# A change to a kernel

A Trainium2 kernel in raw Bass. Each change is traced through the code before it is run; then its result is given, and at the end why.

## The inputs

From the reference program:

~~~python
kernel_name = 'mk_gnn_resnorm_d4_gnn_r8_2c1adf'
~~~

The reference program's inputs, by name, type and shape:

~~~text
x: float32 [6250, 128]
src: int32 [106250]
dst: int32 [106250]
edge_attr_128: float32 [106250, 128]
edge_type_4: int32 [106250]
edge_weight: float32 [106250]
L0_gnn_u: float32 [64, 128]
L0_gnn_W1a: float32 [256, 256]
L0_gnn_b1a: float32 [256]
L0_gnn_W1b: float32 [256, 128]
L0_gnn_b1b: float32 [128]
L0_gnn_W2a: float32 [384, 256]
L0_gnn_b2a: float32 [256]
L0_gnn_W2b: float32 [256, 128]
L0_gnn_b2b: float32 [128]
L1_gnn_W: float32 [128, 128]
L1_gnn_b: float32 [128]
L1_gnn_Wr: float32 [128, 128]
L1_gnn_br: float32 [128]
L1_gnn_gamma: float32 [128]
L1_gnn_beta: float32 [128]
L2_gnn_W: float32 [128, 128]
L2_gnn_b: float32 [128]
L3_gnn_W1: float32 [4, 128, 128]
L3_gnn_root1: float32 [128, 128]
L3_gnn_b1: float32 [128]
L3_gnn_W2: float32 [4, 128, 128]
L3_gnn_root2: float32 [128, 128]
L3_gnn_b2: float32 [128]
~~~

## The kernel

This version passes the check below. Parts that the changes do not touch are left out, as marked.

~~~python
from contextlib import ExitStack
import numpy as np
import concourse.bass as bass
from concourse import mybir
P = 128
N = 6250
E = 106250
F = 128
HID = 256
RELS = 4
U = 4
GE = U * P
SLOTS0 = 8
SLOTS = 8
HOTS = 4
EAS = 4
BASES = 8
BODY = 2 * SLOTS
ITERS = -(-E // (GE * SLOTS))
GROUPS = ITERS * SLOTS
ITERS0 = GROUPS // BODY
WIDE = GROUPS // BODY
DENSE = [q for q in range(BODY) if q % SLOTS in (0, 1, 3, 4, 5)]
SPARSE = [q for q in range(BODY) if q not in DENSE]
D, S = len(DENSE), len(SPARSE)
AW = 36
A_OFF = (0, 2, 10, 18)
A_WIDE = (12, 18, 18, 18)
# ... lines 29 to 31 left out
WIN = 64
LAG = 2
CT = 5
CH = CT * P
CHUNKS = -(-N // (2 * CH)) * 2
NP = CHUNKS * CH
NT = NP // P
FRONT = NP - N
WINDOWS = -(-NP // WIN)
SUB = CH // 2
BT = 2
BLK = BT * P
BLKS = NP // BLK
PAIRS = GROUPS // 2
PU = 2 * U
PAIR_WIN = 72
ACC = NP + PAIR_WIN
PRIME_BANK = 2
SLACK = 2
PER_BLOCK = BLK * E / N / GE
PLAN = 1 + SLACK - FRONT * E / N / GE
LIMIT = [min(GROUPS, int(PER_BLOCK * (k + 1) + PLAN)) for k in range(BLKS)]
RING = 4
LATE, LATE_HOTS, LATE_BANKS, LATE_LAG, NODE_LAG = 6, 4, 3, 2, 3
PRIME_PAIR = 4
EPS = 1e-5
A_AT = [NT * sum(A_WIDE[:u]) for u in range(U + 1)]
A_BANKS = ((0, 13), (13, 26), (26, 38), (38, 50))
A_CODES, A_STAGES = 2, 2
# ... lines 61 to 66 stand in the diff
I32 = mybir.dt.int32
U32 = mybir.dt.uint32
ALU = mybir.AluOpType
ACT = mybir.ActivationFunctionType
AX_X = mybir.AxisListType.X
def gnn(nc, x_rows, x_cols, src, dst, first, etype, eweight, ea_cols, W1a, b1a, b2b, biases, weights, out):
    with ExitStack() as ctx:
        def sb(name, shape, dt=F32):
            return ctx.enter_context(nc.sbuf_tensor(name, shape, dt))
        def sem(name):
            return ctx.enter_context(nc.semaphore(name))
        def sems(name, n):
            return [sem(f"{name}{i}") for i in range(n)]
        tables = [nc.dram_tensor("table_pre", [NP, HID], F32).ap(),
                  nc.dram_tensor("table_gcn", [NP, F], F32).ap(),
# ... lines 82 to 87 left out
        acc = sb("acc", [P, 3, ACC])
        rest = acc[:, 1, 0:NP]
        X = sb("X", [P, NT, F])
# ... lines 91 to 100 left out
        ident = sb("ident", [P, P])
# ... lines 102 to 105 left out
        ones = sb("ones", [P, P])
        mid = sb("mid", [P, U])
        inv_nt = sb("inv_nt", [P, NT])
        rs_nt = sb("rs_nt", [P, NT])
        mean_row = sb("mean_row", [P, F])
# ... lines 111 to 116 left out
        w_gcn, w_res, w_mean = (weight(1280 + i * F, 1, F)[:, 0, :] for i in range(3))
        w_rel = [weight(1664 + i * RELS * F, RELS, F) for i in range(2)]
        w_root = [weight(2688 + i * F, 1, F)[:, 0, :] for i in range(2)]
        bias = sb("bias", [P, 11])
        B1B, B2A0, B2A1, GB, GBR, GAMMA, BETA, MB, RB1, RB2, U0 = range(11)
# ... lines 122 to 124 left out
        stat = sb("stat", [P, 32])
        MINL, MAXL, SLOW, FAST, STEP, WOFF, EPSC, NMEAN, SSQ, VAR, RSTD, SCALE, SHIFT, WMIN, WMAX, WNEG, RNDS, STDB, WMAXP, WNEGP, UNTIL, DEV = range(22)
# ... lines 127 to 131 left out
        bn = sb("bn", [P, 2, CT, 6])
        mv = sb("mv", [P, 2, CT, 2])
        std = sb("std", [P, 2, CT])
# ... lines 135 to 139 left out
        rstd = sb("rstd", [P, 2, CT])
        row_mean, row_half, row_var, row_std, row_rstd, row_shift = (
            sb(f"row_{x}", [P, NT]) for x in ("mean", "half", "var", "std", "rstd", "shift"))
        work = sb("work", [P, 12800])
        def view(at, *shape):
            size = int(np.prod(shape))
            names = "abc"[:len(shape)]
            return work[:, at:at + size].rearrange(
                f"p ({' '.join(names)}) -> p {' '.join(names)}", **dict(zip(names, shape)))
        gat0 = view(0, SLOTS0, U, HID)
        ea = view(8192, EAS, GE)
        hot = view(10240, HOTS, U * WIN)
        hot_lo = work[:, 11264:12288].bitcast(BF16).rearrange("p (s u w) -> p s u w", s=HOTS, u=U)
        hot_hi = work[:, 12288:12288 + HOTS * U * NT // 2].bitcast(BF16).rearrange("p (s u w) -> p s u w", s=HOTS, u=U)
        gat = [view(at, U, F) for at in (0, 512, 1024, 1536, 2048, 2560)]
        late_gat = [view(at, PU, F) for at in (0, 1024, 2048, 6656, 7680, 8704)]
        late_hot = view(10240, LATE_HOTS, PU * PAIR_WIN)
        split2 = view(3840, 2, CT, F)
        x_flat = X[:, :, :].rearrange("p t f -> p (t f)")
        code = x_flat[:, 0:A_CODES * A_AT[U] // 2].bitcast(BF16).rearrange("p (s c) -> p s c", s=A_CODES)
        stage = x_flat[:, 3300:3300 + A_STAGES * NT * AW // 2].bitcast(FP16).rearrange("p (s c) -> p s c", s=A_STAGES)
        iota_h = x_flat[:, 5100:5568].bitcast(FP16)
        codef = x_flat[:, 5568:5568 + TILES]
# ... lines 163 to 169 stand in the diff
        homes = [(t, at + i * SPLIT) for t, at, n in homes for i in range(n)]
        plane, x3, x3_runs = acc[:, 2, :], [], []
        taken = 0
        for k in range(CHUNKS):
# ... lines 174 to 187 left out
        b_rows = view(3840, BT, F)
        b_xT = view(4096, BLK)
        b_u = view(4352, BLK)
        b_v = view(4608, BLK)
        b_w = view(4864, BLK)
        b_mean = view(5120, BLK)
# ... lines 194 to 199 stand in the diff
        xT0 = view(5120, 4, CH)
        pre_rows = view(0, 4, CT, HID)
        xb = view(8960, 2, CH)
        tsum = view(10240, 2, CT, F)
        rows = view(11520, 2, CT, F)
        ratio = view(8960, 2, CH)
        staging_d = view(10240, TILES).bitcast(I32)
# ... lines 207 to 213 stand in the diff
        s_acc, s_sources = sem("s_acc"), sem("s_sources")
        s_rounds = sem("s_rounds")
        gate = sem("gate")
        gathered = sems("gathered", SLOTS)
        hot_ready, seg_done, accumulated = sem("hot_ready"), sem("seg_done"), sem("accumulated")
        slow_hot, slow_seg, slow_added = sem("slow_hot"), sem("slow_seg"), sem("slow_added")
        setup_step = sem("setup_step")
        pass_done, acc_zero, cleared = sem("pass_done"), sem("acc_zero"), sem("cleared")
        table_stored = [sems(f"table{p}_stored", (4, 2, 1, 1, 1)[p]) for p in range(5)]
        STORED = [None, 16 * CHUNKS // 2, 16 * CHUNKS, 16 * BLKS, 16 * BLKS]
        ea_ready = sems("ea_ready", EAS)
        code_ready, a_filled, a_taken = sem("code_ready"), sem("a_filled"), sem("a_taken")
        a_stored, x_ready = sems("a_stored", A_STAGES), sems("x_ready", 2)
        wide_gathered = sems("wide_gathered", S)
        wide_hot, wide_seg, wide_added = sem("wide_hot"), sem("wide_seg"), sem("wide_added")
# ... lines 229 to 235 stand in the diff
            for k in range(CHUNKS):
                body(k, k % 2, k == CHUNKS - 1)
        def blocks(eng, body):
            for k in range(BLKS):
                body(k, k == BLKS - 1)
        def bcols(k):
            return bass.ds(k * BLK, BLK)
        def X_rows(k):
            return X[:, bass.ds(k * BT, BT), :]
# ... lines 245 to 263 left out
        y_done, y_added = sem("y_done"), sem("y_added")
# ... lines 265 to 284 left out
        def start_pe(pe):
            pe.sem_inc(y_done, 4)
            pe.wait_ge(s_weight, 32)
            def body(k, slot, use):
# ... lines 289 to 291 left out
                for t in range(CT):
                    mm = pe.matmul(bank[3 * s + t // 2][:, t % 2 * HID:(t % 2 + 1) * HID], xT0[:, slot, t * P:(t + 1) * P],
# ... lines 294 to 502 left out
        def load_bases(dve, it, slots=BASES):
            return nc.values_load_multi_w_load_instructions(
                basei[0:1, bass.ds(it, slots)], engines=[mybir.EngineType.DVE], min_val=0, max_val=NP)[1]
# ... lines 506 to 525 left out
        def accumulate(dve, at, n, q, ago=0):
# ... lines 527 to 708 left out
        def slow_dve(dve, p, before):
# ... lines 710 to 716 left out
            def step(it, n):
                at = load_bases(dve, it * SLOTS)
                for q in range(SLOTS + LAG):
# ... lines 720 to 724 left out
                    if q >= LAG:
                        there = acc[:, 0, bass.ds(at[q - LAG], WIN)]
                        dve.wait_ge(slow_seg, n + (q - LAG + 1 + RING))
                        dve.wait_ge(slow_added, n + (q - LAG + PRIME_BANK))
                        dve.tensor_tensor(there, there, bank[4 + q % 2][:, 0:WIN], ALU.add).then_inc(slow_added, 1)
# ... lines 730 to 737 left out
            dve.sem_inc(gate, 1)
        def slow_pe(pe, p, before):
            if p == 1:
                pe.sem_inc(slow_seg, RING)
            def step(it, r):
                n = (before * (p - 1) + r) * GROUPS + it * SLOTS
                base = (before + 1) * ((GROUPS // SLOTS0) * 16 * U)
                for q in range(SLOTS):
# ... lines 746 to 749 left out
                    for u in range(U):
                        mm = pe.matmul(bank[4 + q % 2][:, 0:WIN], gat[q % RING][:, u, :], hot[:, q % HOTS, u * WIN:(u + 1) * WIN],
                                       start=(u == 0), stop=(u == U - 1))
                    mm.then_inc(slow_seg, 1)
            with pe.If(before > 0):
                with pe.Fori(0, before) as r:
                    with pe.Fori(0, ITERS) as it:
# ... lines 757 to 771 stand in the diff
            def add(step, at, j):
                there = acc[:, 0, bass.ds(at[SPARSE[j]], WIN)]
                dve.wait_ge(wide_seg, step * S + j + 1)
                dve.wait_ge(wide_added, step * BODY + j)
                dve.tensor_tensor(there, there, bank[4 + j % 2][:, 0:WIN], ALU.add).then_inc(wide_added, 1)
# ... lines 777 to 806 stand in the diff
                n = step * S + j
                pe.wait_ge(wide_gathered[j], (step + 1) * 16 * U)
                pe.wait_ge(wide_hot, n + 1)
                if n >= 2:
                    pe.wait_ge(wide_added, step * BODY + j - 1 if j >= 2 else (step - 1) * BODY + S + j - 1)
                for u in range(U):
                    mm = pe.matmul(bank[4 + j % 2][:, 0:WIN], gat[j][:, u, :], hot[:, n % HOTS, u * WIN:(u + 1) * WIN],
                                   start=(u == 0), stop=(u == U - 1))
# ... lines 815 to 827 stand in the diff
            for it in range(WIDE):
                step = (p - 1) * WIDE + it
                dense(step, 0)
                for j in range(S):
                    node(pe, it, j)
                    if j + 1 < S:
# ... lines 834 to 841 stand in the diff
            return (p - 3) * PAIRS + -(-LIMIT[k] // 2)
        def block_added(eng, p, k):
            eng.wait_ge(wide_added if p < 3 else late_added, added_by(p, k))
# ... lines 845 to 850 left out
        def late_dve(dve, p, before, node):
# ... lines 852 to 854 left out
            for h in range(PAIRS + LATE_LAG):
# ... lines 856 to 862 left out
                if h >= LATE_LAG:
                    m = base + h - LATE_LAG
                    there = acc[:, 0, bass.ds(at[h - LATE_LAG], PAIR_WIN)]
# ... lines 866 to 868 left out
                    dve.tensor_tensor(there, there, bank[4 + m % LATE_BANKS][:, 0:PAIR_WIN], ALU.add).then_inc(late_added, 1)
                if h < PAIRS:
                    dve.wait_ge(late_ones, n + 1)
                    dve.tensor_tensor(hot3, hot3, by, ALU.mult).then_inc(late_ready, 1)
# ... lines 873 to 876 left out
        def late_pe(pe, p, before, node):
            slow_pe(pe, p, before)
            for h in range(PAIRS):
# ... lines 880 to 884 left out
                for u in range(PU):
                    mm = pe.matmul(bank[4 + n % LATE_BANKS][:, 0:PAIR_WIN], late_gat[n % LATE][:, u, :],
# ... lines 887 to 891 left out
        def clear(dve, k):
            dve.sem_inc(gate, 1)
            dve.tensor_copy(acc[:, 0, bcols(k)].rearrange("p (t c) -> p t c", t=BT),
                            zeros_b[:, :].unsqueeze(1).broadcast_to([P, BT, P])).then_inc(cleared, 1)
        def norm_stats(dve, step, k, s, tiles, x_of):
            for j in range(tiles):
                ins = dve.bn_stats(bn[:, s, j, :], x_of(j))
            ins.then_inc(step, 1)
            dve.wait_ge(step, k * 4 + 1)
            dve.sem_inc(gate, 1)
            for j in range(tiles):
                ins = dve.bn_aggr(mv[:, s, j, :], bn[:, s, j, :])
            ins.then_inc(step, 1)
        def norm_root(act, step, root, k, s, tiles):
            act.wait_ge(step, k * 4 + 2)
            act.activation(std[:, s, 0:tiles], mv[:, s, 0:tiles, 1], ACT.Sqrt, bias=stat[:, EPSC:EPSC + 1]).then_inc(root, 1)
        def norm_apply(dve, step, root, k, s, tiles, x_of, to):
            dve.wait_ge(root, k + 1)
            dve.reciprocal(rstd[:, s, 0:tiles], std[:, s, 0:tiles]).then_inc(step, 1)
            dve.wait_ge(step, k * 4 + 3)
            for j in range(tiles):
                ins = dve.tensor_scalar(to(j), x_of(j), mv[:, s, j, 0:1], rstd[:, s, j:j + 1], ALU.subtract, ALU.mult)
            ins.then_inc(step, 1)
# ... lines 915 to 1078 left out
        def node0_dve(dve):
# ... lines 1080 to 1116 left out
            def rest(k, s):
# ... lines 1118 to 1123 left out
            def body(k, s, last):
# ... lines 1125 to 1135 left out
                for t0, n, b in TILES_IN:
                    dve.tensor_tensor(tsum[:, s, t0:t0 + n, :], bank[b][:, 0:n * F].rearrange("p (t f) -> p t f", f=F),
                                      X[:, bass.ds(k * CT + t0, n), :], ALU.add).then_inc(n0_sum, 1)
                dve.wait_ge(n0_sum, k * 2 + 2)
                norm_stats(dve, n0_step, k, s, CT, lambda j: tsum[:, s, j, :])
                if later(k, 1):
                    rest(k - 1, 1 - s)
                if last:
                    applied(k, s)
                    low(k - 1)
                    rest(k, s)
                    low(k)
            dve.wait_ge(n0_deg_row, 16)
            inverse(acc[:, 2, 0:CH], ratio[:, 1, :], 0)
            biased(0, 0)
            dve.wait_ge(n0_node_deg, 16)
            inverse(node_deg[:, :], node_some[:, :], 3)
            mean_of(0, 0)
# ... lines 1154 to 1161 stand in the diff
            act.preload_act_table(ACT.Sqrt)
# ... lines 1163 to 1189 stand in the diff
                pe.wait_ge(n1_xT, k)
# ... lines 1191 to 1253 stand in the diff
            dve.wait_ge(n1_bn, BLKS)
            dve.bn_aggr(mv_y[:, :], bn_y[:, :, :].rearrange("p b c -> p (b c)")).then_inc(n1_one, 1)
            dve.wait_ge(n1_one, 1)
            dve.wait_ge(n1_one, 2)
            dve.reciprocal(stat[:, RSTD:RSTD + 1], stat[:, STDB:STDB + 1]).then_inc(n1_one, 1)
            dve.wait_ge(n1_one, 3)
            dve.tensor_tensor(stat[:, SCALE:SCALE + 1], stat[:, RSTD:RSTD + 1], bias[:, GAMMA:GAMMA + 1], ALU.mult).then_inc(n1_one, 1)
            dve.wait_ge(n1_one, 4)
            dve.tensor_tensor(stat[:, SHIFT:SHIFT + 1], mv_y[:, 0:1], stat[:, SCALE:SCALE + 1], ALU.mult).then_inc(n1_one, 1)
            dve.wait_ge(n1_one, 5)
            dve.tensor_tensor(stat[:, SHIFT:SHIFT + 1], bias[:, BETA:BETA + 1], stat[:, SHIFT:SHIFT + 1],
                              ALU.subtract).then_inc(n1_one, 1)
            def rows_stats(k):
                dve.wait_ge(m_sum, k * 2 + 2)
                dve.sem_inc(gate, 1)
                for j in range(CT):
                    t = k * CT + j
                    ins = dve.bn_stats(bn_row[:, bass.ds(t, 1), :].rearrange("p o c -> p (o c)"), x_row(t))
                ins.then_inc(m_bn, 1)
            def body(k, s, last):
                dve.wait_ge(m_turn, k + 1)
                for t0, n, b in TILES_BACK[s]:
                    x = X[:, bass.ds(k * CT + t0, n), :]
                    dve.tensor_tensor(x, bank[b][:, 0:n * F].rearrange("p (t f) -> p t f", f=F), x, ALU.add).then_inc(m_sum, 1)
# ... lines 1278 to 1298 left out
            def apply(k, s, last):
                for t in range(ON_DVE):
                    t = k * CT + t
                    ins = dve.tensor_scalar(x_row(t), x_row(t), row_mean[:, bass.ds(t, 1)], row_rstd[:, bass.ds(t, 1)],
# ... lines 1303 to 1318 left out
        def batch_norm_act(act):
# ... lines 1320 to 1322 left out
            def body(k, s, last):
# ... lines 1324 to 1326 left out
                act.activation(b_bn[:, s, :], rest[:, cols(k)], ACT.Identity, bias=stat[:, SHIFT:SHIFT + 1],
                               scale=stat[:, SCALE:SCALE + 1]).then_inc(m_u, 1)
# ... lines 1329 to 1332 left out
            def apply(k, s, last):
                for t in range(ON_DVE, CT):
                    t = k * CT + t
                    ins = act.activation(x_row(t), x_row(t), ACT.Identity, bias=row_shift[:, bass.ds(t, 1)],
                                         scale=row_rstd[:, bass.ds(t, 1)])
                ins.then_inc(m_row2, 1)
# ... lines 1339 to 1343 left out
            for k in range(CHUNKS):
                act.wait_ge(m_row, k + 1)
                split_high(act, k, X[:, k * CT:(k + 1) * CT, :]).then_inc(x3_high, 1)
# ... lines 1347 to 1349 left out
        def batch_norm_pe(pe):
            def body(k, s, last):
# ... lines 1352 to 1354 left out
                for t0, n, b in TILES_BACK[s]:
                    for j in range(n):
                        mm = pe.transpose(bank[b][:, j * P:(j + 1) * P], b_bn[:, s, (t0 + j) * P:(t0 + j + 1) * P], ident[:, :])
                mm.then_inc(m_turn, 1)
            chunks(pe, body)
        def batch_norm_sp(sp):
            def store(k, s, last):
                sp.wait_ge(m_row, k + 1)
                sp.sem_inc(gate, 1)
                sp.wait_ge(m_row2, k + 1)
                sp.sem_inc(gate, 1)
                sp.dma_start(node_rows(tables[2], k), X[:, bass.ds(k * CT, CT), :]).then_inc(table_stored[2][0], 16)
# ... lines 1367 to 1379 stand in the diff
            act.activation(rest[:, bcols(k)], bank[1][:, 0:BLK], ACT.Identity, bias=bias[:, RB1 + i:RB1 + i + 1]
                           ).then_inc(rel_emptied, 1)
            if k:
                act.wait_ge(table_stored[p][0], k * 16)
            for t in range(BT):
                act.wait_ge(rel_mm, (i * BLKS + k) * BT + t + 1)
                act.activation(b_rel[:, t, :], bank[2 + t][:, :], ACT.Copy).then_inc(rel_emptied, 1)
        def rel_rows(p, k):
            return block_rows(tables[p].rearrange("(n r) f -> n (r f)", r=RELS), k)
        def rel_sp(sp, p, i):
            def store(k, last):
                sp.wait_ge(rel_emptied, (i * BLKS + k) * 3 + 3)
                sp.sem_inc(gate, 1)
                sp.dma_start(rel_rows(p, k), b_rel).then_inc(table_stored[p][0], 16)
# ... lines 1394 to 1497 stand in the diff
                rel_act(act, 4, 1, k)
            blocks(act, block)
        def node3_pe(pe, k):
            rel_pe(pe, 1, k)
# ... lines 1502 to 1507 left out
        n4_u = sem("n4_u")
        out_stored = sem("out_stored")
        def node4_sum(dve, k):
            block_added(dve, 4, k)
            if k:
                dve.wait_ge(n2_turn2, BLKS + k)
            dve.tensor_tensor(b_xT, acc[:, 0, bcols(k)], rest[:, bcols(k)], ALU.add).then_inc(n4_u, 1)
# ... lines 1515 to 1530 stand in the diff
        def node4_pe_at(pe, g):
            for k in due(g, 1):
                node4_turn(pe, k)
        def node4_dve_at(dve, g):
            for k in due(g, 3):
                node4_apply(dve, k)
            for k in due(g, 2):
                node4_stats(dve, k)
            for k in due(g, 0):
# ... lines 1540 to 1549 stand in the diff
            sp.wait_ge(out_stored, 16 * BLKS)
        @block.sync
        def _(sp):
            start_sp(sp)
# ... lines 1554 to 1561 left out
        @block.gpsimd
# ... lines 1563 to 1582 left out
            node4_act(act)
        @block.tensor
        def _(pe):
            start_pe(pe)
# ... lines 1587 to 1595 stand in the diff
        def _(dve):
            start_dve_votes(dve)
            start_dve_rows(dve)
            start_dve_edges(dve)
# ... lines 1600 to 1608 stand in the diff
    import concourse.bacc as bacc
    from concourse.bass_utils import run_bass_kernel_spmd
    def tiles(a, mode, **kw):
        return np.pad(np.asarray(a), (0, EP - E), mode, **kw).reshape(TILES, P).T
    def by_partition(a):
        return a.reshape(-1, P, a.shape[-1]).transpose(1, 0, 2).reshape(P, -1)
    x = np.pad(np.asarray(x), ((FRONT, 0), (0, 0)))
    src_tiles = tiles(src, "constant", constant_values=-1)
# ... lines 1617 to 1643 left out
~~~

## The check

Each version is built for the chip and then run in the instruction-level simulator with its race detector on. The run must end, and the outputs must be finite and agree with the reference within bounds. A version can fail by a data race, a semaphore race, a deadlock, NaN or inf, wrong values, a read of memory that it has not written, or a refusal by the build. The simulator fills memory that was never written with NaN and refuses most reads of bytes that still belong to an earlier tile. The race detector takes semaphore waits and drains, with what follows from them, as order. Queue order serves between TensorE's matmuls and transposes, except in the row-tile case below; on another engine it does not order a compute instruction's write after an earlier compute instruction's read, whatever the distance. It also counts as data races, when nothing orders them, two engines on one PSUM bank and 32-partition quadrant, reads included; two matmuls from different row tiles of one tiling mode into one bank and quadrant; and two Pool instructions in which different Q7 cores both read or both write the same 16 partitions, the cores being counted from each operand's start partition. A wait on an engine's compute instruction covers its earlier compute instructions. Most reads of SBUF or PSUM bytes last written under another tensor's name are refused, padding included.

## Change 1, to the kernel above

~~~diff
--- before.py
+++ after.py
@@ -61,6 +61,8 @@
 A_PARTS = ((0, 9, 0), (9, 17, 1), (17, 25, 2), (25, 34, 0), (34, 42, 1), (42, 50, 2))
 A_RING = (9, 8, 8)
 SPLITS = 3
+UNITS = [[k for k in range(BLKS) if it * BODY < LIMIT[k] <= (it + 1) * BODY] for it in range(WIDE)]
+UNIT = 3 * BT
 F32 = mybir.dt.float32
 BF16 = mybir.dt.bfloat16
 FP16 = mybir.dt.float16
@@ -163,7 +165,6 @@
         a_at = (6656, 8276, 11264)
         a_ring = [work[:, at:at + n * D * AW // 2].bitcast(FP16).rearrange("p (d c) -> p d c", d=D)
                   for at, n in zip(a_at, A_RING)]
-        d_sum = view(9716, D, AW)
         SPLIT = SPLITS * F // 2
         homes = [(src_lo, 0, 4), (src_hi, 0, 4), (work, 3072, 4), (w1a[:, :, :].rearrange("p c n -> p (c n)"), 0, 2), (b1a_row, 0, 1),
                  (more, 0, 2)]
@@ -194,6 +195,9 @@
         b_sum = view(5376, BT, F)
         b_rel = view(5632, BT, RELS * F)
         b_bn = view(6912, 2, CH)
+        b1_xT, b1_u, b1_v, b1_w, b1_mean = (view(3840 + i * 2 * BLK, 2, BLK) for i in range(5))
+        u_z, u_min = view(3840, UNIT, F), view(4608, UNIT, F)
+        u_xT = view(5376, BLK)
         aggT = view(3840, 2, CH)
         xT = view(5120, 2, CH)
         h2T = view(6400, 2, 2 * CH)
@@ -207,7 +211,7 @@
         staging_c = view(11072, GROUPS).bitcast(I32)
         bank = [ctx.enter_context(nc.psum_tensor(f"bank{i}", [P, 512], F32)) for i in range(8)]
         A_BANKS_AT = (6, 7)
-        D_BANK = 6
+        D_BANKS = (6, 7)
         s_idx, s_idx2, s_param, s_weight = sem("s_idx"), sem("s_idx2"), sem("s_param"), sem("s_weight")
         s_const, s_ident, s_prep, s_vote, s_all = sem("s_const"), sem("s_ident"), sem("s_prep"), sem("s_vote"), sem("s_all")
         s_codes = sem("s_codes")
@@ -229,7 +233,7 @@
         late_gathered = sems("late_gathered", LATE)
         late_ones, late_ready, late_seg, late_added = sem("late_ones"), sem("late_ready"), sem("late_seg"), sem("late_added")
         a_ready, a_used = sems("a_ready", 3), sem("a_used")
-        d_taken, s_mean = sem("d_taken"), sem("s_mean")
+        s_mean = sem("s_mean")
         pre_done, pre_added, relu_done = sem("pre_done"), sem("pre_added"), sem("relu_done")
         block = ctx.enter_context(nc.Block())
         def chunks(eng, body):
@@ -757,15 +761,13 @@
                         step(it, r)
             pe.wait_ge(slow_added, before * (p * GROUPS) + PRIME_BANK)
             pe.sem_inc(gate, 1)
-        WIDE_BLOCKS = [[k for k in range(BLKS) if it * BODY < LIMIT[k] <= (it + 1) * BODY] for it in range(WIDE)]
-        def ready(it, i):
-            return WIDE_BLOCKS[it - 1][i:i + 1] if it else []
         def due(g, delay):
             return [k for k in range(BLKS) if -(-LIMIT[k] // 2) - 1 + delay == g]
-        def wide_dve(dve, p, before, node, finish):
+        def wide_dve(dve, p, before, node):
             slow_dve(dve, p, before)
-            def hot_of(step, it, j):
-                n = step * S + j
+            start = (p - 1) * WIDE
+            def hot_of(n):
+                it, j = divmod(n - start * S, S)
                 if n >= HOTS:
                     dve.wait_ge(wide_seg, n - HOTS + 1)
                 one_hot_of(dve, it * BODY + SPARSE[j], hot[:, n % HOTS, :]).then_inc(wide_hot, 1)
@@ -777,30 +779,30 @@
             def add_dense(step, at, i):
                 there = acc[:, 0, bass.ds(at[DENSE[i]], AW)]
                 dve.wait_ge(wide_added, step * BODY + (S + i))
-                dve.scalar_tensor_tensor(there, d_sum[:, i, :], stat[:, FAST:FAST + 1], there, ALU.mult, ALU.add
-                                         ).then_inc(wide_added, 1)
+                dve.scalar_tensor_tensor(there, bank[D_BANKS[step % 2]][:, i * AW:(i + 1) * AW], stat[:, FAST:FAST + 1], there,
+                                         ALU.mult, ALU.add).then_inc(wide_added, 1)
+            for j in range(HOTS):
+                hot_of(start * S + j)
+            following = load_bases(dve, 0) + load_bases(dve, BASES)
             for it in range(WIDE):
-                step = (p - 1) * WIDE + it
-                at = load_bases(dve, it * BODY) + load_bases(dve, it * BODY + BASES)
-                for j in range(HOTS):
-                    hot_of(step, it, j)
+                step = start + it
+                at, following = following, ()
                 for j in range(S):
                     node(dve, it, j)
-                    if j == S - 2:
-                        dve.wait_ge(a_used, (step + 1) * len(A_PARTS))
-                        dve.tensor_copy(d_sum, bank[D_BANK][:, 0:D * AW].rearrange("p (d w) -> p d w", w=AW)
-                                        ).then_inc(d_taken, 1)
                     add(step, at, j)
-                    if j + HOTS < S:
-                        hot_of(step, it, j + HOTS)
+                    if it + 1 < WIDE or j + HOTS < S:
+                        hot_of(step * S + j + HOTS)
+                    if it + 1 < WIDE and j in LOAD_AT:
+                        following = following + load_bases(dve, (it + 1) * BODY + len(following))
                 node(dve, it, S)
-                dve.wait_ge(d_taken, step + 1)
+                dve.wait_ge(a_used, (step + 1) * len(A_PARTS))
                 for i in range(D):
                     add_dense(step, at, i)
                 dve.wait_ge(wide_added, (step + 1) * BODY)
-            for k in WIDE_BLOCKS[-1]:
-                finish(dve, k)
-        def wide_pe(pe, p, before, node, finish):
+            for j in range(S + 1):
+                node(dve, WIDE, j)
+        LOAD_AT = (0, 3)
+        def wide_pe(pe, p, before, node):
             slow_pe(pe, p, before)
             pe.wait_ge(x3_low, p * CHUNKS)
             def segment(step, j):
@@ -815,13 +817,13 @@
                 mm.then_inc(wide_seg, 1)
             def dense(step, i):
                 lo, hi, slot = A_PARTS[i]
-                if i == 0 and step:
-                    pe.wait_ge(d_taken, step)
+                if i == 0 and step >= 2:
+                    pe.wait_ge(wide_added, (step - 1) * BODY)
                 pe.wait_ge(a_ready[slot], (step * 2 + (i // 3 + 1)) * 16)
                 for t in range(lo, hi):
                     moving = a_ring[slot][:, :, 0:(hi - lo) * AW].rearrange("p d (h w) -> p d h w", w=AW)[:, :, t - lo, :]
                     for c in range(SPLITS):
-                        mm = pe.matmul(bank[D_BANK][:, 0:D * AW].rearrange("p (d w) -> p d w", w=AW),
+                        mm = pe.matmul(bank[D_BANKS[step % 2]][:, 0:D * AW].rearrange("p (d w) -> p d w", w=AW),
                                        x3[t][:, c * F:(c + 1) * F], moving, start=(t == 0 and c == 0),
                                        stop=(t == NT - 1 and c == SPLITS - 1))
                 mm.then_inc(a_used, 1)
@@ -834,8 +836,8 @@
                         dense(step, j + 1)
                     segment(step, j)
                 node(pe, it, S)
-            for k in WIDE_BLOCKS[-1]:
-                finish(pe, k)
+            for j in range(S + 1):
+                node(pe, WIDE, j)
         def added_by(p, k):
             if p < 3:
                 return (p - 1) * WIDE * BODY + -(-LIMIT[k] // BODY) * BODY
@@ -1154,8 +1156,8 @@
             dve.wait_ge(n0_dsc, 2)
             dve.reciprocal(dsc[:, :], dtmp[:, :]).then_inc(n0_dsc, 1)
             chunks(dve, body)
-        (n1_row, n1_turn, n1_xT, n1_res, n1_rs, n1_mean, n1_mm, n1_relu, n1_y, n1_bn, n1_one, n1_bc, n1_root) = (
-            sem(f"n1_{x}") for x in ("row", "turn", "xT", "res", "rs", "mean", "mm", "relu", "y", "bn", "one", "bc", "root"))
+        (n1_row, n1_turn, n1_xT, n1_res, n1_rs, n1_mean, n1_mm, n1_relu, n1_y, n1_bn, n1_one, n1_bc, n1_root, n1_u) = (
+            sem(f"n1_{x}") for x in ("row", "turn", "xT", "res", "rs", "mean", "mm", "relu", "y", "bn", "one", "bc", "root", "u"))
         def node1_act(act):
             act.wait_ge(n0_step, CHUNKS * 4)
             act.wait_ge(n0_inv_nt, 16)
@@ -1163,27 +1165,36 @@
             act.activation(rs_nt[:, :], inv_nt[:, :], ACT.Sqrt).then_inc(n1_root, 1)
             act.wait_ge(n1_root, 1)
             def spread(k):
-                if k:
-                    act.wait_ge(n1_bc, k)
+                if k >= 2:
+                    act.wait_ge(n1_bc, k - 1)
                 for j in range(BT):
-                    ins = act.activation(b_w[:, j * P:(j + 1) * P], ident[:, :], ACT.Copy, scale=rs_nt[:, k * BT + j:k * BT + j + 1])
+                    ins = act.activation(b1_w[:, k % 2, j * P:(j + 1) * P], ident[:, :], ACT.Copy,
+                                         scale=rs_nt[:, k * BT + j:k * BT + j + 1])
                 ins.then_inc(n1_rs, 1)
+            def residual(k):
+                act.wait_ge(n1_turn, k + 1)
+                if k >= 2:
+                    act.wait_ge(n1_res, k - 1)
+                act.activation(b1_xT[:, k % 2, :], bank[0][:, 0:BLK], ACT.Copy).then_inc(n1_xT, 1)
+                act.wait_ge(n1_res, k + 1)
+                if k >= 2:
+                    act.wait_ge(n1_y, k - 1)
+                act.activation(b1_u[:, k % 2, :], bank[1][:, 0:BLK], ACT.Relu, bias=bias[:, GBR:GBR + 1]).then_inc(n1_u, 1)
             spread(0)
-            def block(k, last):
-                act.wait_ge(n1_turn, k + 1)
-                if k:
-                    act.wait_ge(n1_res, k)
-                act.activation(b_xT, bank[0][:, 0:BLK], ACT.Copy).then_inc(n1_xT, 1)
-                act.wait_ge(n1_res, k + 1)
-                if k:
-                    act.wait_ge(n1_y, k)
-                act.activation(b_u, bank[1][:, 0:BLK], ACT.Relu, bias=bias[:, GBR:GBR + 1]).then_inc(n1_relu, 1)
-                if not last:
-                    spread(k + 1)
+            spread(1)
+            residual(0)
+            for k in range(BLKS):
+                if k + 2 < BLKS:
+                    spread(k + 2)
                 act.wait_ge(n1_mm, k + 1)
-                act.activation(b_v, bank[2][:, 0:BLK], ACT.Relu, bias=bias[:, GB:GB + 1]).then_inc(n1_relu, 1)
-            blocks(act, block)
+                if k >= 2:
+                    act.wait_ge(n1_y, k - 1)
+                act.activation(b1_v[:, k % 2, :], bank[2][:, 0:BLK], ACT.Relu, bias=bias[:, GB:GB + 1]).then_inc(n1_relu, 1)
+                if k + 1 < BLKS:
+                    residual(k + 1)
         def node1_turn(pe, k):
+            if k >= BLKS:
+                return
             pe.wait_ge(n1_rs, k + 1)
             if k:
                 pe.wait_ge(n1_mean, k)
@@ -1191,63 +1202,55 @@
             else:
                 pe.wait_ge(s_acc, 3)
                 pe.wait_ge(n0_step, CHUNKS * 4)
-            pe.matmul(bank[3][:, 0:BLK], ones[:, :], b_w, start=True, stop=True).then_inc(n1_bc, 1)
+            pe.matmul(bank[3][:, 0:BLK], ones[:, :], b1_w[:, k % 2, :], start=True, stop=True).then_inc(n1_bc, 1)
             for j in range(BT):
                 mm = pe.transpose(bank[0][:, j * P:(j + 1) * P], X[:, k * BT + j, :], ident[:, :])
             mm.then_inc(n1_turn, 1)
-        def node1_mm(pe, k):
+        def node1_res(pe, k):
+            if k >= BLKS:
+                return
             pe.wait_ge(n1_xT, k + 1)
             if k:
-                pe.wait_ge(n1_relu, k * 2)
-            pe.matmul(bank[1][:, 0:BLK], w_res[:, :], b_xT, start=True, stop=True).then_inc(n1_res, 1)
+                pe.wait_ge(n1_u, k)
+            pe.matmul(bank[1][:, 0:BLK], w_res[:, :], b1_xT[:, k % 2, :], start=True, stop=True).then_inc(n1_res, 1)
+        def node1_mm(pe, k):
             pe.wait_ge(n1_mean, k + 1)
-            pe.matmul(bank[2][:, 0:BLK], w_gcn[:, :], b_mean, start=True, stop=True).then_inc(n1_mm, 1)
+            if k:
+                pe.wait_ge(n1_relu, k)
+            pe.matmul(bank[2][:, 0:BLK], w_gcn[:, :], b1_mean[:, k % 2, :], start=True, stop=True).then_inc(n1_mm, 1)
         def node1_mean(dve, k):
             block_added(dve, 1, k)
-            if k:
-                dve.wait_ge(n1_mm, k)
+            if k >= 2:
+                dve.wait_ge(n1_mm, k - 1)
             dve.wait_ge(n1_bc, k + 1)
-            dve.tensor_tensor(b_mean, acc[:, 0, bcols(k)], bank[3][:, 0:BLK], ALU.mult).then_inc(n1_mean, 1)
+            dve.tensor_tensor(b1_mean[:, k % 2, :], acc[:, 0, bcols(k)], bank[3][:, 0:BLK], ALU.mult).then_inc(n1_mean, 1)
         def node1_y(dve, k):
             dve.wait_ge(n1_mean, k + 1)
             clear(dve, k)
-            dve.wait_ge(n1_relu, k * 2 + 2)
-            dve.tensor_tensor(rest[:, bcols(k)], b_u, b_v, ALU.add).then_inc(n1_y, 1)
+            dve.wait_ge(n1_u, k + 1)
+            dve.wait_ge(n1_relu, k + 1)
+            dve.tensor_tensor(rest[:, bcols(k)], b1_u[:, k % 2, :], b1_v[:, k % 2, :], ALU.add).then_inc(n1_y, 1)
             dve.wait_ge(n1_y, k + 1)
             skip = 0 if k else FRONT
             dve.bn_stats(bn_y[:, k, :], rest[:, k * BLK + skip:(k + 1) * BLK]).then_inc(n1_bn, 1)
         def node1_pe(pe, it, j):
-            if j == 0:
-                for k in ready(it, 0):
-                    node1_turn(pe, k)
-            if j == 1:
-                for k in ready(it, 0):
+            if it == 1 and j == 0:
+                node1_turn(pe, 0)
+            if it == 1 and j == 1:
+                node1_res(pe, 0)
+            for i, k in enumerate(UNITS[it - 1] if it else ()):
+                if j == (1, 4, 5)[i]:
                     node1_mm(pe, k)
-            if j == 2:
-                for k in ready(it, 1):
-                    node1_turn(pe, k)
-            if j == 4:
-                for k in ready(it, 1):
-                    node1_mm(pe, k)
+                if j == (2, 5, 6)[i]:
+                    node1_turn(pe, k + 1)
+                if j == (3, 6, 6)[i]:
+                    node1_res(pe, k + 1)
         def node1_dve(dve, it, j):
-            if j == 0:
-                for k in ready(it, 0):
+            for i, k in enumerate(UNITS[it - 1] if it else ()):
+                if j == (0, 3, 5)[i]:
                     node1_mean(dve, k)
-            if j == 2:
-                for k in ready(it, 0):
+                if j == (2, 5, 6)[i]:
                     node1_y(dve, k)
-            if j == 3:
-                for k in ready(it, 1):
-                    node1_mean(dve, k)
-            if j == 5:
-                for k in ready(it, 1):
-                    node1_y(dve, k)
-        def node1_pe_last(pe, k):
-            node1_turn(pe, k)
-            node1_mm(pe, k)
-        def node1_dve_last(dve, k):
-            node1_mean(dve, k)
-            node1_y(dve, k)
         m_u, m_turn, m_sum, m_bn, m_step, m_root, m_row, m_row2 = (
             sem(f"m_{x}") for x in ("u", "turn", "sum", "bn", "step", "root", "row", "row2"))
         def batch_norm_dve(dve):
@@ -1367,13 +1370,14 @@
             chunks(sp, store)
         rel_xT, rel_root_mm, rel_mm, rel_emptied = (sem(f"rel_{x}") for x in ("xT", "root_mm", "mm", "emptied"))
         def rel_pe(pe, i, k):
+            turned = u_xT if i == 0 else b_xT
             k = i * BLKS + k
             pe.wait_ge(rel_xT, k + 1)
             if k:
                 pe.wait_ge(rel_emptied, k * 3)
-            pe.matmul(bank[1][:, 0:BLK], w_root[i][:, :], b_xT, start=True, stop=True).then_inc(rel_root_mm, 1)
+            pe.matmul(bank[1][:, 0:BLK], w_root[i][:, :], turned, start=True, stop=True).then_inc(rel_root_mm, 1)
             for t in range(BT):
-                pe.matmul(bank[2 + t][:, :], b_xT[:, t * P:(t + 1) * P], w_rel[i].rearrange("p r f -> p (r f)"),
+                pe.matmul(bank[2 + t][:, :], turned[:, t * P:(t + 1) * P], w_rel[i].rearrange("p r f -> p (r f)"),
                           start=True, stop=True).then_inc(rel_mm, 1)
         def rel_act(act, p, i, k):
             act.wait_ge(rel_root_mm, i * BLKS + k + 1)
@@ -1394,104 +1398,115 @@
             blocks(sp, store)
         (n2_mean, n2_mm, n2_min, n2_exp, n2_u, n2_z, n2_sum, n2_step, n2_root, n2_turn2, n2_kept) = (
             sem(f"n2_{x}") for x in ("mean", "mm", "min", "exp", "u", "z", "sum", "step", "root", "turn2", "kept"))
-        def node2_mm(pe, k):
-            block_added(pe, 2, k)
-            if k:
-                pe.wait_ge(n2_z, k)
-            for j in range(BT):
-                mm = pe.matmul(bank[0][:, j * F:(j + 1) * F], acc[:, 0, (k * BT + j) * P:(k * BT + j + 1) * P], w_mean[:, :],
+        def unit_bank(j):
+            return bank[0][:, j * F:(j + 1) * F] if j < 4 else bank[1][:, (j - 4) * F:(j - 3) * F]
+        def unit_tiles(u):
+            return range(len(UNITS[u]) * BT)
+        def node2_mm(pe, u):
+            first, last = UNITS[u][0], UNITS[u][-1]
+            block_added(pe, 2, last)
+            if u:
+                pe.wait_ge(rel_xT, first)
+                pe.wait_ge(rel_emptied, first * 3)
+            for j in unit_tiles(u):
+                mm = pe.matmul(unit_bank(j), acc[:, 0, (first * BT + j) * P:(first * BT + j + 1) * P], w_mean[:, :],
                                start=True, stop=True)
             mm.then_inc(n2_mm, 1)
-        def node2_turn(pe, k):
-            pe.wait_ge(n2_step, k * 4 + 4)
+        def node2_turn(pe, u, k):
+            pe.wait_ge(n2_step, u * 4 + 4)
             if k:
                 pe.wait_ge(rel_xT, k)
             for j in range(BT):
-                mm = pe.transpose(bank[7][:, j * P:(j + 1) * P], X[:, k * BT + j, :], ident[:, :])
+                mm = pe.transpose(bank[0][:, j * P:(j + 1) * P], X[:, k * BT + j, :], ident[:, :])
             mm.then_inc(n2_turn2, 1)
-        def node2_rel(pe, k):
-            rel_pe(pe, 0, k)
+        bn_u, mv_u, std_u, rstd_u = (x[:, :, :, :].rearrange("p s t c -> p (s t) c") if len(x.shape) == 4 else
+                                     x[:, :, :].rearrange("p s t -> p (s t)") for x in (bn, mv, std, rstd))
         def node2_act(act):
             act.preload_act_table(ACT.Exp)
-            def block(k, last):
-                act.wait_ge(n2_min, k + 1)
-                act.activation(b_sum.rearrange("p t f -> p (t f)"), b_w, ACT.Exp).then_inc(n2_exp, 1)
-                norm_root(act, n2_step, n2_root, k, 0, BT)
-                act.wait_ge(n2_turn2, k + 1)
-                if k:
-                    act.wait_ge(rel_mm, k * BT)
-                act.activation(b_xT, bank[7][:, 0:BLK], ACT.Copy).then_inc(rel_xT, 1)
-                rel_act(act, 3, 0, k)
-                act.wait_ge(rel_emptied, k * 3 + 3)
-                act.sem_inc(gate, 1)
-                act.dma_start(rel_rows(3, k), b_rel).then_inc(table_stored[3][0], 16)
-            blocks(act, block)
-        def node2_dve(dve, k):
-            block_added(dve, 2, k)
-            if k == 0:
+            for u, blks in enumerate(UNITS):
+                n = len(blks) * BT
+                act.wait_ge(n2_u, u * 2 + 1)
+                act.activation(u_min[:, 0:n, :], u_min[:, 0:n, :], ACT.Exp).then_inc(n2_exp, 1)
+                act.wait_ge(n2_step, u * 4 + 2)
+                act.activation(std_u[:, 0:n], mv_u[:, 0:n, 1], ACT.Sqrt, bias=stat[:, EPSC:EPSC + 1]).then_inc(n2_root, 1)
+                for k in blks:
+                    act.wait_ge(n2_turn2, k + 1)
+                    if k:
+                        act.wait_ge(rel_mm, k * BT)
+                    act.activation(u_xT, bank[0][:, 0:BLK], ACT.Copy).then_inc(rel_xT, 1)
+                    rel_act(act, 3, 0, k)
+                    act.wait_ge(rel_emptied, k * 3 + 3)
+                    act.sem_inc(gate, 1)
+                    act.dma_start(rel_rows(3, k), b_rel).then_inc(table_stored[3][0], 16)
+        def unit_x(u):
+            t = UNITS[u][0] * BT
+            return X[:, t:t + len(UNITS[u]) * BT, :]
+        def node2_sums(dve, u):
+            blks, tiles = UNITS[u], unit_tiles(u)
+            n, first = len(tiles), UNITS[u][0] * BT
+            block_added(dve, 2, blks[-1])
+            if u == 0:
                 dve.wait_ge(s_mean, 32)
                 dve.wait_ge(n0_inv_nt, 16)
             else:
-                dve.wait_ge(n2_sum, k)
-            dve.wait_ge(n2_mm, k + 1)
-            for j in range(BT):
-                ins = dve.scalar_tensor_tensor(b_v[:, j * F:(j + 1) * F], bank[0][:, j * F:(j + 1) * F],
-                                               inv_nt[:, k * BT + j:k * BT + j + 1], mean_row[:, :], ALU.mult, ALU.add)
+                dve.wait_ge(n2_step, u * 4)
+            dve.wait_ge(n2_mm, u + 1)
+            for j in tiles:
+                ins = dve.scalar_tensor_tensor(u_z[:, j, :], unit_bank(j), inv_nt[:, first + j:first + j + 1], mean_row[:, :],
+                                               ALU.mult, ALU.add)
             ins.then_inc(n2_z, 1)
-            dve.wait_ge(n2_z, k + 1)
-            dve.tensor_scalar(b_w, b_v, 0.0, None, ALU.min).then_inc(n2_min, 1)
-            clear(dve, k)
-            dve.wait_ge(n2_min, k + 1)
-            dve.tensor_tensor(b_u, b_v, b_w, ALU.subtract).then_inc(n2_u, 1)
-            dve.wait_ge(n2_u, k * 2 + 1)
-            dve.tensor_tensor(b_u, b_u, X_rows(k).rearrange("p t f -> p (t f)"), ALU.add).then_inc(n2_u, 1)
-            dve.wait_ge(n2_u, k * 2 + 2)
-            dve.wait_ge(n2_exp, k + 1)
-            total = b_sum.rearrange("p t f -> p (t f)")
-            dve.scalar_tensor_tensor(total, total, -1.0, b_u, ALU.add, ALU.add).then_inc(n2_sum, 1)
-            dve.wait_ge(n2_sum, k + 1)
-            norm_stats(dve, n2_step, k, 0, BT, lambda j: b_sum[:, j, :])
-            norm_apply(dve, n2_step, n2_root, k, 0, BT, lambda j: b_sum[:, j, :], lambda j: X[:, k * BT + j, :])
+            dve.wait_ge(n2_z, u + 1)
+            dve.tensor_scalar(u_min[:, 0:n, :], u_z[:, 0:n, :], 0.0, None, ALU.min).then_inc(n2_min, 1)
+            dve.wait_ge(n2_min, u + 1)
+            dve.tensor_tensor(u_z[:, 0:n, :], u_z[:, 0:n, :], u_min[:, 0:n, :], ALU.subtract).then_inc(n2_u, 1)
+            for k in blks:
+                clear(dve, k)
+            dve.wait_ge(n2_u, u * 2 + 1)
+            dve.tensor_tensor(u_z[:, 0:n, :], u_z[:, 0:n, :], unit_x(u), ALU.add).then_inc(n2_u, 1)
+        def node2_norm(dve, u):
+            n, first = len(unit_tiles(u)), UNITS[u][0] * BT
+            dve.wait_ge(n2_u, u * 2 + 2)
+            dve.wait_ge(n2_exp, u + 1)
+            dve.scalar_tensor_tensor(u_z[:, 0:n, :], u_min[:, 0:n, :], -1.0, u_z[:, 0:n, :], ALU.add, ALU.add).then_inc(n2_sum, 1)
+            dve.wait_ge(n2_sum, u + 1)
+            for j in range(n):
+                ins = dve.bn_stats(bn_u[:, j, :], u_z[:, j, :])
+            ins.then_inc(n2_step, 1)
+            dve.wait_ge(n2_step, u * 4 + 1)
+            for j in range(n):
+                ins = dve.bn_aggr(mv_u[:, j, :], bn_u[:, j, :])
+            ins.then_inc(n2_step, 1)
+            dve.wait_ge(n2_root, u + 1)
+            dve.reciprocal(rstd_u[:, 0:n], std_u[:, 0:n]).then_inc(n2_step, 1)
+            dve.wait_ge(n2_step, u * 4 + 3)
+            for j in range(n):
+                ins = dve.tensor_scalar(X[:, first + j, :], u_z[:, j, :], mv_u[:, j, 0:1], rstd_u[:, j:j + 1],
+                                        ALU.subtract, ALU.mult)
+            ins.then_inc(n2_step, 1)
         def node2_pe(pe, it, j):
-            if j == 0:
-                for k in ready(it, 0):
-                    node2_mm(pe, k)
-            if j == 1:
-                for k in ready(it, 0):
-                    node2_turn(pe, k)
-            if j == 2:
-                for k in ready(it, 0):
-                    node2_rel(pe, k)
-                for k in ready(it, 1):
-                    node2_mm(pe, k)
-            if j == 4:
-                for k in ready(it, 1):
-                    node2_turn(pe, k)
-            if j == 5:
-                for k in ready(it, 1):
-                    node2_rel(pe, k)
-        def node2_dve_at(dve, it, j):
-            if j == 0:
-                for k in ready(it, 0):
-                    node2_dve(dve, k)
-            if j == 3:
-                for k in ready(it, 1):
-                    node2_dve(dve, k)
-        def node2_pe_last(pe, k):
-            node2_mm(pe, k)
-            node2_turn(pe, k)
-            node2_rel(pe, k)
+            if it and j == 1:
+                node2_mm(pe, it - 1)
+            for i, k in enumerate(UNITS[it - 1] if it else ()):
+                if j == 4 + i:
+                    rel_pe(pe, 0, k)
+                if j == 3 + i:
+                    node2_turn(pe, it - 1, k)
+        def node2_dve(dve, it, j):
+            if it and j == 1:
+                node2_sums(dve, it - 1)
+            if it and j == 2:
+                node2_norm(dve, it - 1)
         def node3_dve(dve, k):
             block_added(dve, 3, k)
             if k:
                 dve.wait_ge(rel_xT, BLKS + k)
             dve.tensor_tensor(b_u, acc[:, 0, bcols(k)], rest[:, bcols(k)], ALU.add).then_inc(n2_sum, 1)
-            dve.wait_ge(n2_sum, BLKS + k + 1)
+            dve.wait_ge(n2_sum, len(UNITS) + k + 1)
             clear(dve, k)
         def node3_act(act):
             act.preload_act_table(ACT.Relu)
             def block(k, last):
-                act.wait_ge(n2_sum, BLKS + k + 1)
+                act.wait_ge(n2_sum, len(UNITS) + k + 1)
                 if k:
                     act.wait_ge(rel_mm, (BLKS + k) * BT)
                 act.activation(b_xT, b_u, ACT.Relu).then_inc(rel_xT, 1)
@@ -1515,16 +1530,16 @@
         def node4_stats(dve, k):
             dve.wait_ge(n2_turn2, BLKS + k + 1)
             dve.tensor_tensor(b_sum, bank[0][:, 0:BLK].rearrange("p (t f) -> p t f", f=F), X_rows(k), ALU.add).then_inc(n2_sum, 1)
-            dve.wait_ge(n2_sum, 2 * BLKS + k + 1)
-            norm_stats(dve, n2_step, BLKS + k, 0, BT, lambda j: b_sum[:, j, :])
+            dve.wait_ge(n2_sum, len(UNITS) + BLKS + k + 1)
+            norm_stats(dve, n2_step, len(UNITS) + k, 0, BT, lambda j: b_sum[:, j, :])
         def node4_apply(dve, k):
             if k:
                 dve.wait_ge(out_stored, k * 16)
-            norm_apply(dve, n2_step, n2_root, BLKS + k, 0, BT, lambda j: b_sum[:, j, :], lambda j: b_rows[:, j, :])
+            norm_apply(dve, n2_step, n2_root, len(UNITS) + k, 0, BT, lambda j: b_sum[:, j, :], lambda j: b_rows[:, j, :])
         def node4_turn(pe, k):
             pe.wait_ge(n4_u, k + 1)
             if k:
-                pe.wait_ge(n2_sum, 2 * BLKS + k)
+                pe.wait_ge(n2_sum, len(UNITS) + BLKS + k)
             for j in range(BT):
                 mm = pe.transpose(bank[0][:, j * P:(j + 1) * P], b_xT[:, j * P:(j + 1) * P], ident[:, :])
             mm.then_inc(n2_turn2, 1)
@@ -1540,10 +1555,10 @@
                 node4_sum(dve, k)
         def node4_act(act):
             act.preload_act_table(ACT.Sqrt)
-            blocks(act, lambda k, last: norm_root(act, n2_step, n2_root, BLKS + k, 0, BT))
+            blocks(act, lambda k, last: norm_root(act, n2_step, n2_root, len(UNITS) + k, 0, BT))
         def node4_sp(sp):
             def store(k, last):
-                sp.wait_ge(n2_step, (BLKS + k) * 4 + 4)
+                sp.wait_ge(n2_step, (len(UNITS) + k) * 4 + 4)
                 sp.sem_inc(gate, 1)
                 sp.dma_start(block_rows(out, k), b_rows).then_inc(out_stored, 16)
             blocks(sp, store)
@@ -1587,9 +1602,9 @@
             rounds, before = load_rounds(pe)
             pass0_pe(pe, rounds)
             node0_pe(pe, rounds)
-            wide_pe(pe, 1, before, node1_pe, node1_pe_last)
+            wide_pe(pe, 1, before, node1_pe)
             batch_norm_pe(pe)
-            wide_pe(pe, 2, before, node2_pe, node2_pe_last)
+            wide_pe(pe, 2, before, node2_pe)
             late_pe(pe, 3, before, node3_pe_at)
             late_pe(pe, 4, before, node4_pe_at)
         @block.vector
@@ -1600,9 +1615,9 @@
             rounds, before = load_rounds(dve)
             pass0_dve(dve, rounds)
             node0_dve(dve)
-            wide_dve(dve, 1, before, node1_dve, node1_dve_last)
+            wide_dve(dve, 1, before, node1_dve)
             batch_norm_dve(dve)
-            wide_dve(dve, 2, before, node2_dve_at, node2_dve)
+            wide_dve(dve, 2, before, node2_dve)
             late_dve(dve, 3, before, node3_dve_at)
             late_dve(dve, 4, before, node4_dve_at)
 def kernel(x, src, dst, edge_attr_128, edge_type_4, edge_weight, **w):
~~~

### Trace

1. Hunks in order.
- Constants: `UNITS`, `UNIT` = 6 tiles.
- `d_sum` is dropped.
- Views `b1_*` (3840 to 6400), `u_z`, `u_min`, `u_xT`.
- `D_BANKS` = (6, 7). `d_taken` goes, `n1_u` comes.
- `wide_dve`: hot slots cross step borders, base loads come one step ahead, dense adds read PSUM.
- `wide_pe`: dense alternates banks.
- node1: two-slot buffers, new PE/DVE/ACT schedule.
- `rel_pe` picks `u_xT`.
- node2 works per unit, on banks 0 and 1.
- node3 and node4: counts shift from BLKS to `len(UNITS)`.
- Call sites lose `finish`.

2. Numbers. NP = 6400, NT = 50, BLKS = 25, GROUPS = 208, WIDE = 13, S = 6, D = 10. LIMIT runs 6, 15, 23, 32, 40, 49, 57, ..., 185, 193, 202, 208. UNITS is {0,1}, {2,3}, {4}, {5,6}, ..., {19,20}, {21}, {22,23,24}. None is empty, all 25 blocks occur once, and the largest has 3 blocks, so UNIT = 6 holds and the triples `(1, 4, 5)[i]` never overrun.

3. Space. `b1_mean` ends at 6400, below `a_ring` at 6656 and above the x3 home that ends at 3840. `u_z` is 3840–4608, `u_min` 4608–5376, `u_xT` 5376–5632, and `b_rel` follows at 5632. The live set within each pass is disjoint, and `work` does not grow.

4. Dense banks. Step s writes bank 6 + s%2. Could it overwrite a sum that DVE still reads? For step >= 2 PE waits `wide_added, (step - 1) * BODY`, which is every add of step s−2. Step 2 waits 16, step 13 waits 192. `add_dense` reads after `wait_ge(a_used, (step + 1) * len(A_PARTS))`, six parts per step. At most one `start` occurs per bank per step (`t == 0 and c == 0`), which clears the bank's bits as the Trainium skill's PSUM page describes, and nothing else is accumulating in it. DVE reads one bank while PE fills the other.

5. Operand rules. `scalar_tensor_tensor` now takes one PSUM tensor, an SBUF pointer scalar and an SBUF tensor. The PSUM page allows VectorE one PSUM tensor input, so this is legal; the output is SBUF.

6. Bank 7 on its first use, step 1. Earlier use by `A_BANKS_AT` is in pass 0; PE first waits `x3_low, p * CHUNKS`, and segment 0 of step 0 waits `wide_hot` from DVE after node0. The left-out pass 0 lines hide its other readers. For step 13 (bank 7), the batch norm's rows must be split before `x3_low` reaches 20. In pass 3 the late banks 4–6 follow DVE's finished adds; the late PE waits themselves are left out.

7. Hot slots. The prologue makes n = 0..3; then at j, n = step*6 + j + 4, with `wide_seg >= n − 3` = step*6+j+1, exactly what `add(step, at, j)` awaited. The last step stops at j = 1. `divmod` gives n = 6 as (1, 0). Pass 2 starts at 78 and its first wait of 75 is met. PE segment n waits n+1. The counts agree.

8. Bases. `following` loads 8 at j = 0 and 8 at j = 3, indices (it+1)*16 and +8. Are two sets of 16 values too many, and is `() + load_bases(...)` legal if the second result is a list? The printed lines show neither the register limit nor the return type. Both stay open build risks; neither is shown to fail.

9. node1, first trip (it = 1). PE j0 `node1_turn(0)`, DVE j0 mean(0) on `n1_bc` 1. PE j1 res(0) then mm(0); ACT's residual(0) has copied xT. j2: DVE y(0) needs u(0), v(0), both from j1 work; PE turn(1). j3: PE res(1), DVE mean(1). j4: mm(1). j5: y(1), turn(2). j6: res(2). At it = 2 mean(2) finds `n1_bc` = 3.

10. Does the ACT order close a cycle? ACT runs spread(k+2), v(k), residual(k+1). PE gives mm(k) before turn(k+1) and res(k+1). residual(k+1) awaits y(k−1), whose u and v are already done. Spread(k+2) awaits bc(k), which has passed. In unit {4} at it 3, turn(5) comes at j2, and unit {5,6} then uses it.

11. Last trip, unit {22,23,24}. PE j5: i=1 gives turn(24), then i=2 gives mm(24), which awaits mean(24). DVE j5 runs y(23), then mean(24) on `n1_bc` 25. y(23) needs v(23), from mm(23) at j4, and u(23), from res(23) at j3. PE j6 gives res(24); turn(25) and res(25) return. ACT finishes residual(24) then v(24), and y(24) at j6 ends. No cycle.

12. node1 reuse. Slot k%2: `b1_mean` waits `n1_mm` k−1, `b1_xT` `n1_res` k−1, `b1_u` and `b1_v` `n1_y` k−1, `b1_w` `n1_bc` k−1. Each means the k−2 reader finished. Banks 0, 1, 2, 3 wait on `n1_xT`, `n1_u`, `n1_relu`, `n1_mean` at k.

13. node2 PE. j1 mm(u): bank 0 (tiles 0–3) and bank 1 (4, 5) after `rel_xT >= first`, `rel_emptied >= first*3`, so ACT has emptied both. j3 turn(k0); j4 rel(k0), turn(k1); j5 rel(k1), turn(k2); j6 rel(k2). Turn overwrites bank 0 after `n2_step` 4u+4, hence after DVE's reads.

14. node2 DVE and ACT. Exp overwrites `u_min` in place after `n2_u` 2u+1, the subtract that read it. DVE's X add touches `u_z` only. `node2_norm` awaits `n2_u` 2u+2 and `n2_exp`. Next unit's `u_z` write awaits `n2_step` 4u, the earlier apply. `clear` follows `n2_mm`, so PE has read `acc`. `mv_u` and `std_u` rewrites follow the same `n2_step` values. Could ACT's block loop stall the next exp? Its rel matmuls were issued by PE at j4–j6 of the same step, before the next mm.

15. Does a later reader meet wrong counts? Units give 13 `n2_sum`, 52 `n2_step`, 13 `n2_root`; node3 waits 13+k+1, node4 38+k+1, (13+k)*4, and root 13+k+1. `n2_turn2` stays 25 per pass. node3's `b_u` lies inside `u_z`; its `block_added` wait on later DVE adds covers the old reads.

16. Weighing. The riskiest new access is the direct PSUM read in `add_dense` against the next dense matmuls; `pe.wait_ge(wide_added, (step - 1) * BODY)` closes it. No fault was found; the remaining doubt is the register load and tuple join of step 8 and the left-out lines. The forecast is a pass.

Verdict before the run: it passes the check (chance of passing: 79 in 100).

### Result

The version passed the check. It also gave the right result on a Trainium2 chip.

## Why change 1 passed

A near version failed with a data race:

~~~text
PsumBankConflict: PSUM bank conflict (core 0): DVE READ(bank3) and the earlier PE WRITE(bank3) both use PSUM bank 3, partitions 0-31, and nothing orders them: the earlier instruction is PE instruction #6717 and engine DVE is only synchronized with PE instructions through #6714.
Prior Instruction I-30376 :  PE Matmult wait:S[n1_rs]>=2 out=[dt.float32@bank3_set+256:[[512, 128], [1, 256]]] in=[dt.float32@work_set+5632:[[12800, 128], [1, 256]], dt.float32@ones_set:[[128, 128], [1, 128]]] start_tensor_calc=True stop_tensor_calc=True tile_size=(128, 128) tile_position=(0, 0)  update:S[n1_bc]++1
[cut]
~~~

From that version to this one (the hunks that bear on the fault; 5 others are left out):

~~~diff
--- before.py
+++ after.py
@@ -1187,25 +1187,23 @@
                 if k + 2 < BLKS:
                     spread(k + 2)
-                if k + 1 < BLKS:
-                    residual(k + 1)
                 act.wait_ge(n1_mm, k + 1)
                 if k >= 2:
                     act.wait_ge(n1_y, k - 1)
-                act.activation(b1_v[:, k % 2, :], n1_bank(2, k), ACT.Relu, bias=bias[:, GB:GB + 1]).then_inc(n1_relu, 1)
-        def n1_bank(b, k):
-            return bank[b][:, k % 2 * BLK:(k % 2 + 1) * BLK]
+                act.activation(b1_v[:, k % 2, :], bank[2][:, 0:BLK], ACT.Relu, bias=bias[:, GB:GB + 1]).then_inc(n1_relu, 1)
+                if k + 1 < BLKS:
+                    residual(k + 1)
         def node1_turn(pe, k):
             if k >= BLKS:
                 return
             pe.wait_ge(n1_rs, k + 1)
-            if k >= 2:
-                pe.wait_ge(n1_mean, k - 1)
-                pe.wait_ge(n1_xT, k - 1)
-            elif k == 0:
+            if k:
+                pe.wait_ge(n1_mean, k)
+                pe.wait_ge(n1_xT, k)
+            else:
                 pe.wait_ge(s_acc, 3)
                 pe.wait_ge(n0_step, CHUNKS * 4)
-            pe.matmul(n1_bank(3, k), ones[:, :], b1_w[:, k % 2, :], start=True, stop=True).then_inc(n1_bc, 1)
+            pe.matmul(bank[3][:, 0:BLK], ones[:, :], b1_w[:, k % 2, :], start=True, stop=True).then_inc(n1_bc, 1)
             for j in range(BT):
-                mm = pe.transpose(bank[0][:, k % 2 * BLK + j * P:k % 2 * BLK + (j + 1) * P], X[:, k * BT + j, :], ident[:, :])
+                mm = pe.transpose(bank[0][:, j * P:(j + 1) * P], X[:, k * BT + j, :], ident[:, :])
             mm.then_inc(n1_turn, 1)
         def node1_res(pe, k):
@@ -1226,5 +1224,5 @@
                 dve.wait_ge(n1_mm, k - 1)
             dve.wait_ge(n1_bc, k + 1)
-            dve.tensor_tensor(b1_mean[:, k % 2, :], acc[:, 0, bcols(k)], n1_bank(3, k), ALU.mult).then_inc(n1_mean, 1)
+            dve.tensor_tensor(b1_mean[:, k % 2, :], acc[:, 0, bcols(k)], bank[3][:, 0:BLK], ALU.mult).then_inc(n1_mean, 1)
         def node1_y(dve, k):
             dve.wait_ge(n1_mean, k + 1)
@@ -1242,12 +1240,13 @@
                 node1_res(pe, 0)
             for i, k in enumerate(UNITS[it - 1] if it else ()):
-                if j == (0, 2, 5)[i]:
+                if j == (1, 4, 5)[i]:
+                    node1_mm(pe, k)
+                if j == (2, 5, 6)[i]:
                     node1_turn(pe, k + 1)
-                if j == (1, 4, 6)[i]:
+                if j == (3, 6, 6)[i]:
                     node1_res(pe, k + 1)
-                    node1_mm(pe, k)
         def node1_dve(dve, it, j):
             for i, k in enumerate(UNITS[it - 1] if it else ()):
-                if j == (0, 3, 4)[i]:
+                if j == (0, 3, 5)[i]:
                     node1_mean(dve, k)
                 if j == (2, 5, 6)[i]:
~~~

The near version broke on PSUM bank 3 in node1. PE writes the broadcast for block k there and DVE's `node1_mean` reads it. This version orders the two in `node1_turn`: `if k:` gives `pe.wait_ge(n1_mean, k)`, so the matmul for block k starts after the read for block k−1.

The near version gave each block half a bank, `bank[b][:, k % 2 * BLK:(k % 2 + 1) * BLK]`, and relaxed that wait to `pe.wait_ge(n1_mean, k - 1)` for `k >= 2`, with none on `n1_mean` for k = 1. Its matmul #6717 carries only `n1_rs` >= 2 and writes `bank3_set+256`, so it is block 1.

The DVE read is likely `node1_mean` of block 0, which waits `n1_bc` >= 1. Counting back two transposes from #6717 puts block 0's matmul at #6714, the number through which DVE is synchronized.

The deciding rule is on the PSUM page of the Trainium skill and in the message: two engines on one bank and quadrant collide even at disjoint columns. Half-bank double buffering therefore does not separate them. The other node1 banks have full waits in this version too, `n1_xT`, `n1_u` and `n1_relu` at k; the printed hunks show a looser form in the near version only for `n1_xT`.

The trace in hindsight. The forecast was right. Step 12 decided it: "Banks 0, 1, 2, 3 wait on `n1_xT`, `n1_u`, `n1_relu`, `n1_mean` at k". Of these the printed hunks show that the near version had loosened `n1_mean` and `n1_xT`. Step 16 put the greatest risk in `add_dense`; its wait does close that access. 

The result settles step 8's doubts: the build accepted the two sets of 16 base values and the joins of `load_bases` results. It also settles, for the checker and the chip run, the unseen pass 0 and late PE waits that step 6 left open.

To carry over. When a change double-buffers PSUM or relaxes a reuse wait by one trip, check whether the two slots share a bank and quadrant. If they do, the write on one engine and the other engine's latest read of that bank must still be ordered, as by the writer's wait here, the first trips included.
